# A change to a kernel

A Trainium2 kernel in raw Bass. Each change is traced through the code before it is run; then its result is given, and at the end why.

## The inputs

From the reference program:

~~~python
kernel_name = 'mk_xattn_ffn_d1_seqx_r4_ca4cc9'
~~~

The reference program's inputs, by name, type and shape:

~~~text
x: float32 [2, 512, 256]
ctx_1024: float32 [2, 1024, 256]
L0_xattn_W_Q: float32 [256, 256]
L0_xattn_b_Q: float32 [256]
L0_xattn_W_K: float32 [256, 256]
L0_xattn_b_K: float32 [256]
L0_xattn_W_V: float32 [256, 256]
L0_xattn_b_V: float32 [256]
L0_xattn_W_O: float32 [256, 256]
L0_xattn_b_O: float32 [256]
L0_ffn_router_w: float32 [8, 256]
L0_ffn_router_bias: float32 [8]
L0_ffn_sw1: float32 [256, 512]
L0_ffn_sw3: float32 [256, 512]
L0_ffn_sw2: float32 [512, 256]
L0_ffn_ew1: float32 [8, 256, 256]
L0_ffn_ew2: float32 [8, 256, 256]
~~~

## The kernel

This version passes the check below. Parts that the changes do not touch are left out, as marked.

~~~python
from contextlib import ExitStack
import concourse.bass as bass
from concourse import mybir
F32 = mybir.dt.float32
F32R = mybir.dt.float32r
BF16 = mybir.dt.bfloat16
I32 = mybir.dt.int32
ALU = mybir.AluOpType
ACT = mybir.ActivationFunctionType
AX = mybir.AxisListType
P = 128
B, S, T, D = 2, 512, 1024, 256
NH, DK = 16, 16
NE, HS = 8, 512
HT = HS // P
N = 512
KT = D // P
GH = 4
NG = B * NH // GH
HG = NH // GH
QT = S // P
KP = T // P // 2
UG = GH * KP
NU = NG * UG
# ... lines 25 to 31 left out
DVE_ENDS = 6
# ... lines 33 to 35 left out
SLOTS = 3
PR = 8
EARLY = NE
NTL = EARLY + NE + 9
XW = D + 1
XV = 8
NQ = (NTL + 1) // 2
SHARED = EARLY // 2
# ... lines 44 to 47 left out
def xattn_ffn(nc, x, ctxT, wqT, wkT, wvT, woP, smalls, bias_rows, sw1, sw3, sw2, ew1, ew2, out):
# ... lines 49 to 60 left out
    def around_unit(n):
        todo = []
        if n >= 4:
            q = n // 4 - 1
            if q < NU // 4:
                todo += [("pv", q, n % 4 // 2, n % 2)]
        big, r = n // UG, n % UG
        if r == 11 and big + 1 < NG:
            todo += [("negmax", big + 1)]
        g = big - 1
# ... lines 71 to 77 stand in the diff
            if g == DVE_ENDS and r == 12:
                todo += [("norm", g)]
        g = big - 2
        if 0 <= g < DVE_ENDS:
            if r == 5:
                todo += [("sums", g)]
# ... lines 84 to 95 stand in the diff
        if r == 5:
            todo += [("var2", 0)]
        if r == 9:
            todo += [("norm2", 0)]
        if r == 12:
            todo += [("xpose2", 0)]
# ... lines 102 to 108 stand in the diff
    steps = [("stats", 0), ("rstd", 0), ("split", 0), ("split", 1), ("norm1", 0), ("split", 2), ("split", 3)]
    steps += [("job", 0), ("job", 1), ("job", 2), ("mid", 0), ("mid", 1), ("mid", 2), ("job", 3), ("mid", 3)]
    steps += [("job", 4), ("mid", 4), ("split", 4), ("job", 5), ("mid", 5), ("stats", 1), ("rstd", 1)]
    steps += [("job", 6), ("mid", 6), ("job", 7), ("mid", 7), ("norm1", 1), ("job", 8), ("job", 9)]
    steps += [("split", 5), ("split", 6), ("job", 10)]
    beside_max = {0: [11], 2: [12, 13], 4: [14], 6: [15], 8: [16], 10: [17], 12: [18], 13: [19],
                  15: [20], 17: [21], 19: [22], 21: [23]}
    for m in range(LEAD):
        steps.append(("max", m))
        steps += [("job", n) for n in beside_max.get(m, [])]
        if m == 3:
            steps += [("mid", 12), ("mid", 13)]
        if m == UG + 1:
            steps.append(("negmax", 0))
    steps.append(("clear",))
    for n in range(NU + 6):
        if n < NU:
# ... lines 126 to 148 stand in the diff
        return D * len(tiles_of(q))
    ring_at = {}
# ... lines 151 to 165 stand in the diff
        if st[0] == "unit":
            for i in range(2):
                tile_at[("score", st[1], i)] = len(tile_at)
        if st[0] == "negmax" and st[1] or st[0] == "sums" and st[1] < DVE_ENDS:
            tile_at[st] = len(tile_at)
    ALL_TILES = len(tile_at)
    def tiles_upto(n):
        return tile_at[("score", n, 1)] + 1
    NSW = 6
# ... lines 175 to 184 left out
    with ExitStack() as ctx:
        def sb(name, shape, dt):
            return ctx.enter_context(nc.sbuf_tensor(name, shape, dt))
        def sem(name):
            return ctx.enter_context(nc.semaphore(name))
        psum = ctx.enter_context(nc.psum_tensor("psum", [P, 8, N], F32))
        bank = [psum[:, i, :] for i in range(8)]
# ... lines 192 to 195 left out
        SWH = sb("SWH", [P, NSW, 1024], F32R)
        WH = sb("WH", [P, 10, N], F32R)
        XT = sb("XT", [P, 8, N], F32R)
        PB = sb("PB", [P, PR, 2 * N], F32)
        VA = sb("VA", [P, B, 8, NH, DK + 1], F32)
        S2 = sb("S2", [P, 4, 1024], F32R)
        slots = [(t[:, i:i + 2, :], t[:, i + 2:i + 4, :]) for t, i in ((EWT, 12), (S2, 0), (EWT, 8))]
        QS = [q.rearrange("p a b -> p (a b)").rearrange("p (j t) -> p j t", j=GH) for q, _ in slots]
        KS = [k.rearrange("p a b -> p (a b)").rearrange("p (j t) -> p j t", j=GH) for _, k in slots]
        RAW = sb("RAW", [P, 2, N], F32)
        TMP = sb("TMP", [P, 3, N], F32)
# ... lines 207 to 214 left out
        ident = sb("ident", [P, P], F32)
# ... lines 216 to 227 left out
        nhl = sb("nhl", [P, 2, QT, 2, GH], F32R)
        rs = sb("rs", [P, 8, 8], F32)
        desc = sb("desc", [P, NE], F32)
# ... lines 231 to 236 stand in the diff
        rsum_hl = sb("rsum_hl", [P, 2, GH * N // P], F32R)
        xnf = sb("xn", [P, 8 * XW], F32)
        xnw = xnf[:, :].rearrange("p (t c) -> p t c", c=XW)
        xn = xnw[:, :, 0:D]
        nrow = xnf[0:2 * GH, 6 * XW:6 * XW + N]
        wraw = PB[:, 4:6, :].rearrange("p a b -> p (a b)").rearrange("p (w k n) -> p w k n", w=4, k=KT)
        woraw = PB[:, 6, :].rearrange("p (g n) -> p g n", g=HG)
# ... lines 244 to 246 left out
        wo_hl = [WH[:, 6 + 2 * i:8 + 2 * i, :].rearrange("p a b -> p (a b)").rearrange("p (g n) -> p g n", g=HG)
                 for i in range(2)]
        xt_hl = [XT[:, 4 * i:4 * i + 4, :].rearrange("p (k b) n -> p k b n", b=2) for i in range(2)]
        U = [TMP[:, 0, :], TMP[:, 1, :]]
        RC = TMP[:, 2, :]
        kq_sum = U
        ao = [[WH[:, 2 * i + u, :] for u in range(2)] for i in range(3)] + [[XT[:, 1, :], XT[:, 3, :]]]
        hid = [[t[:, 2 * i + u, :] for u in range(2)] for t in (QS[1], KS[1]) for i in range(2)]
# ... lines 255 to 271 left out
        before = sb("before", [P, NE, NE], F32)
# ... lines 273 to 323 left out
        ring_full = sem("ring_full")
# ... lines 325 to 327 left out
        exp_done = sem("exp_done")
        pv_done = sem("pv_done")
        u_ready = sem("u_ready")
        a_hi = sem("a_hi")
        a_lo = sem("a_lo")
# ... lines 333 to 337 left out
        su_loaded = sem("su_loaded")
        su_recip = sem("su_recip")
# ... lines 340 to 343 left out
        rc_scaled = sem("rc_scaled")
        rc_ready = sem("rc_ready")
# ... lines 346 to 352 stand in the diff
        order_consts = sem("order_consts")
        both_ready = sem("both_ready")
# ... lines 355 to 360 left out
        x_sorted = [sem(f"x_sorted{b}") for b in range(B)]
        xs_loaded = [sem(f"xs_loaded{i}") for i in range(len(LOADS))]
# ... lines 363 to 368 stand in the diff
        x_lo = sem("x_lo")
        h_done = sem("h_done")
# ... lines 371 to 373 left out
        h_lo = sem("h_lo")
# ... lines 375 to 377 left out
        def ring_bank(st, i=0):
            return bank[4 + 2 * (ring_at[st] % 2) + i]
        def slot_empty(st):
            return ring_empty[ring_at[st] % 2]
# ... lines 382 to 388 stand in the diff
            return 16 * (2 if kq_jobs[c][:3] == ("K", 1, 0) else 1)
        def ys_count(q):
# ... lines 391 to 393 left out
        def wait_first_bias(eng):
            eng.wait_ge(*freed(("negmax", 0)))
# ... lines 396 to 401 left out
        def _(sp):
# ... lines 403 to 417 left out
            def store_parts(c):
                kind, b, m, tb = kq_jobs[c]
# ... lines 420 to 431 left out
            def fill_first_stack(c):
                kind, b, m, tb = kq_jobs[c]
# ... lines 434 to 446 left out
            def load_stack(g):
                b, hg, s = g // HG, g % HG, g % SLOTS
# ... lines 449 to 469 left out
                    sp.wait_ge(exp_done, tile_at[("negmax", g)] + 1)
# ... lines 471 to 497 left out
            def sums_out(g):
                sp.wait_ge(u_ready, g + 1)
                if g:
                    sp.wait_ge(su_recip, g)
                sp.dma_start(sums16[:, :], U[g % 2][DK::32, :]).then_inc(su_loaded, 16)
            def sums_in(g):
                sp.wait_ge(su_split, g + 1)
                if g:
                    done = ("sums", g - 1)
                    sp.wait_ge(*((scores_done, tile_at[done] + 1) if done in tile_at else (ring_full, ring_at[done] + 1)))
                for i in range(2):
                    sp.dma_start(raw(RU[DK + i::32, :]), raw(rsum_hl[:, i, :])).then_inc(ru_loaded, 16)
            def copy_x(b):
                sp.wait_ge(xn_ready, 12 + 4 * b)
                sp.wait_ge(pv_done, 4 * HG * KP * (b + 1))
                dst = xq[b].rearrange("p (t c) -> p t c", c=XW)
                sp.dma_start(dst[:, :, 0:D], xn[:, 4 * b:4 * b + 4, :]).then_inc(x_copied[b], 16)
# ... lines 515 to 529 left out
            for g in range(NG):
# ... lines 531 to 538 left out
                if g:
                    sums_out(g - 1)
                if g + 1 < NG:
                    load_bias(g + 1)
                if g:
# ... lines 544 to 551 stand in the diff
            for i in range(3, len(LOADS)):
                load_xs(i)
            ot = out.rearrange("(b p t) d -> p b t d", b=B, p=P)
            for b in range(B):
                last = NQ if b else SHARED + NE // 2
                for q in range(last - YR, last):
                    sp.wait_ge(ys_stored[q % YR], ys_count(q))
                if b:
                    sp.wait_ge(combined, 4)
# ... lines 561 to 564 left out
                for i in range(2):
                    sp.wait_ge(combined, 4 * b + 2 * i + 2)
# ... lines 567 to 570 left out
        def _(pool):
            pool.memset(exp_in[:, :], 0.0).then_inc(exp_zero, 1)
# ... lines 573 to 592 left out
            pool.tensor_scalar(identr[:, :], ident[:, :], 1.0, 1.0, ALU.mult, ALU.mult).then_inc(consts_r, 1)
            pool.tensor_scalar(selr[:, :], sel[:, :], 1.0, 1.0, ALU.mult, ALU.mult).then_inc(consts_r, 1)
            pool.memset(VA[:, :, :, :, DK:DK + 1], 1.0).then_inc(consts, 1)
# ... lines 596 to 624 left out
                    pool.wait_ge(scores_done, tile_at[("negmax", g - 2)] + 1)
# ... lines 626 to 691 left out
            pool.tensor_scalar(rows128[:, :], column[:, NE:2 * NE + 1], float(P), 0.0, ALU.mult, ALU.add).then_inc(order_consts, 1)
            for g in range(NG):
                for c in chunks_last[g - 1] if g else ():
                    split_chunk(c)
                if g == NG - 3:
                    pool.wait_ge(pv_done, 4 * HG * KP)
# ... lines 698 to 701 left out
                if g >= 2:
                    pool.wait_ge(exp_done, tile_at[("sums", g - 2)] + 1)
                    pool.tensor_tensor(RC, U[g % 2], RC, ALU.mult).then_inc(rc_scaled, 1)
                    pool.wait_ge(rc_scaled, g - 1)
                    hg = (g - 2) % HG
                    pool.tensor_scalar(RC, RC, bv_sb[:, hg:hg + 1], None, ALU.add).then_inc(rc_ready, 1)
# ... lines 708 to 711 left out
                if g >= 2:
                    pool.wait_ge(a_hi, g - 1)
                    pool.tensor_tensor(ao[(g - 2) % HG][1], RC, raw(ao[(g - 2) % HG][0]), ALU.subtract)\
                        .then_inc(a_lo, 1)
# ... lines 716 to 730 left out
            def scatter_y(q):
                pool.wait_ge(y_out, q + 1)
                for j, i in enumerate(tiles_of(q)):
                    pool.indirect_dma_start(ys_d, bass.IndirectOffsetOnAxis(sidx[:, i:i + 1], 0),
                                            ys[q % YR][:, j * D:(j + 1) * D], None).then_inc(ys_stored[q % YR], 16)
            sort_x(0)
            pool.wait_ge(pv_done, 4 * NG * KP)
            write_ids(xq[1], 1, 1)
# ... lines 739 to 747 stand in the diff
            def split_high(i):
                it = splits[i]
# ... lines 750 to 756 left out
            def job(n):
                kind, b, m, tb = jobs[n]
                if kind == "T":
                    act.wait_ge(jobs_done, n + 1)
                    act.activation(xt_hl[0][:, m, b, :], bank[n % 4][:, :], ACT.Copy).then_inc(xt_hi, 1)
# ... lines 762 to 784 left out
            def unit(n):
# ... lines 786 to 793 left out
                for i in range(2):
                    t = tile_at[("score", n, i)]
                    act.wait_ge(scores_done, t + 1)
                    act.activation(PB[:, n % PR, i * N:(i + 1) * N], bank[t % 3], ACT.Exp,
# ... lines 798 to 805 stand in the diff
                    act.wait_ge(pv_done, 4 * (NU // 4 - 1))
                e = HT * tb + k
                if e >= 4:
                    act.wait_ge(ht_ready, e - 3)
                act.activation(PB[:, e % 4, N:], h_bank(p, 0), ACT.Silu).then_inc(g_ready, 1)
            def group(kind, q):
                w = width(q)
                if kind == "tx":
# ... lines 814 to 816 left out
                    act.activation(xb[q % 2][0][:, 0:w], bank[0][:, 0:w], ACT.Copy).then_inc(x_hi, 1)
                elif kind == "th":
# ... lines 819 to 821 left out
                    act.activation(hs[q % 2][:, 0:w], bank[1][:, 0:w], ACT.Gelu).then_inc(gelu_done, 1)
                elif kind == "tt":
# ... lines 824 to 826 left out
                    act.activation(hb[q % 2][0][:, 0:w], bank[2][:, 0:w], ACT.Copy).then_inc(h_hi, 1)
                else:
                    act.wait_ge(y_done, q + 1)
# ... lines 830 to 837 stand in the diff
            for st in steps:
                if st[0] == "split":
# ... lines 840 to 844 left out
                elif st[0] == "evac" and st[1] < DVE_ENDS:
# ... lines 846 to 852 left out
                    act.activation(U[g % 2], acc, ACT.Copy).then_inc(u_ready, 1)
                elif st[0] == "norm" and st[1] < DVE_ENDS:
# ... lines 855 to 858 left out
                    if g == HG:
                        act.wait_ge(ring_full, ring_at[("oproj", 0)] + 1)
                    act.activation(ao[g % HG][0], RC, ACT.Copy).then_inc(a_hi, 1)
                elif st[0] == "sums" and st[1] < DVE_ENDS:
                    g = st[1]
                    act.wait_ge(scores_done, tile_at[st] + 1)
                    if g:
                        act.wait_ge(a_lo, g)
                    act.activation(RC, bank[tile_at[st] % 3], ACT.Copy).then_inc(exp_done, 1)
                elif st[0] == "negmax":
                    g = st[1]
                    if g == 0:
                        act.wait_ge(ring_full, ring_at[st] + 1)
                        act.activation(nrow, ring_bank(st)[0:2 * GH, :], ACT.Copy).then_inc(slot_empty(st), 1)
# ... lines 873 to 879 left out
                    act.activation(nrow, bank[t % 3][0:2 * GH, :], ACT.Copy).then_inc(exp_done, 1)
                elif st[0] == "xpose2":
                    b = st[1]
                    act.wait_ge(ring_full, ring_at[st] + 1)
                    for i in range(2):
                        act.activation(xt_hl[0][:, i, b, :], ring_bank(st, i), ACT.Copy).then_inc(t2_hi, 1)
                elif st[0] == "router":
                    b = st[1]
# ... lines 888 to 895 stand in the diff
                    group(*st)
        @block.vector
        def _(dve):
            chain = [0]
            def link(ins):
                chain[0] += 1
                ins.then_inc(dve_chain, 1)
                dve.wait_ge(dve_chain, chain[0])
            def variances(b):
                ts = slice(4 * b, 4 * b + 4)
                for t in range(4 * b, 4 * b + 4):
                    last = dve.bn_aggr(mv[:, t, :], stats[:, t, :])
# ... lines 908 to 915 left out
            def normalise(t):
                dve.tensor_scalar(xn[:, t, :], x_sb[:, t, :], mv[:, t, 0:1], rstd[:, t:t + 1],
                                  ALU.subtract, ALU.mult).then_inc(xn_ready, 1)
# ... lines 919 to 929 left out
            def job(n):
                kind, b, m, tb = jobs[n]
# ... lines 932 to 945 left out
            def route(st):
# ... lines 947 to 953 left out
                ring_wait(st)
# ... lines 955 to 957 left out
                dve.tensor_copy(rs[:, 0, 0:1], lg[:, 0, 0:1]).then_inc(slot_empty(st), 1)
# ... lines 959 to 963 left out
            def choose(b, k):
                if b == 0 and k == 0:
                    dve.wait_ge(pv_done, 4 * HG * KP)
# ... lines 967 to 980 left out
            def gates(b):
# ... lines 982 to 993 left out
                link(dve.tensor_tensor(both, both, bc(col(7)), ALU.mult))
                link(dve.tensor_tensor(dst, prod, both, ALU.add))
                flat = dst.rearrange("p t e -> p (t e)")
                link(dve.tensor_tensor(work[b][:, 0:64].rearrange("p (k n) -> p k n", k=2), chosen(b), twice(flat), ALU.mult))
                link(dve.tensor_reduce(gk[:, b].rearrange("p k t -> p (k t)"),
                                       work[b][:, 0:64].rearrange("p (k e) -> p k e", e=NE), AX.X, ALU.add))
            def chosen(b):
# ... lines 1001 to 1014 stand in the diff
                elif e == HT:
                    dve.wait_ge(ring_full, ring_at[("y", 0)] + 1)
                link(dve.tensor_copy(hi, gt))
                dve.tensor_tensor(lo, gt, raw(hi), ALU.subtract).then_inc(ht_ready, 1)
            def add_y(tb, half):
                if half:
                    ring_wait(("y", tb))
                else:
                    dve.wait_ge(y_half, tb + 1)
                for t in range(2 * half, 2 * half + 2):
# ... lines 1025 to 1031 stand in the diff
                    link(last)
            last1 = lambda v, n: v.rearrange("p (a o) -> p a o", o=1).broadcast_to([P, v.shape[1], n])
            mid1 = lambda v, n: v.rearrange("p (o a) -> p o a", o=1).broadcast_to([P, n, v.shape[1]])
# ... lines 1035 to 1039 left out
            def totals(b):
                ring_wait(("rank", b))
                rk = work[b][:, 344:384]
                dve.tensor_copy(rk, ring_bank(("rank", b))[:, 0:40]).then_inc(slot_empty(("rank", b)), 1)
                dve.wait_ge(*freed(("rank", b)))
# ... lines 1045 to 1055 left out
            def place_early(part):
# ... lines 1057 to 1060 left out
                if part == 0:
                    dve.wait_ge(order_consts, 14)
                    count, _ = totals(0)
# ... lines 1064 to 1071 left out
                else:
                    rank = w[:, 344:376].rearrange("p (t e) -> p t e", e=NE)
# ... lines 1074 to 1085 left out
            def place_late(part):
                w = work[1]
                tiles, first, ends = spots(1)
                count, jump = w[:, 512:520], w[:, 520:528]
                base, grid = cube(1, 480, 4, NE), cube(1, 568, 4, NE)
                if part == 0:
                    total, rank = totals(1)
# ... lines 1093 to 1101 left out
            def experts(b):
# ... lines 1103 to 1120 left out
            def combine(b, t):
                dve.wait_ge(yk_loaded[t], 16 * (b + 1))
                dst = x_sb[:, 4 * b + t, :]
                for k in range(2):
                    last = dve.scalar_tensor_tensor(out=dst, in0=yk[:, t, k], scalar=gk[:, b, k, t:t + 1], in1=dst,
# ... lines 1126 to 1135 stand in the diff
                    hi, lo = xb[q % 2]
                    dve.tensor_tensor(lo[:, 0:w], bank[0][:, 0:w], raw(hi[:, 0:w]), ALU.subtract).then_inc(x_lo, 1)
                else:
                    dve.wait_ge(h_hi, q + 1)
                    hi, lo = hb[q % 2]
                    dve.tensor_tensor(lo[:, 0:w], bank[2][:, 0:w], raw(hi[:, 0:w]), ALU.subtract).then_inc(h_lo, 1)
            def ring_wait(st):
                dve.wait_ge(ring_full, ring_at[st] + 1)
            def maxima(m):
# ... lines 1145 to 1147 left out
                ring_wait(("max", m))
                k0 = 4 + 2 * (ring_at[("max", m)] % 2)
                dve.tensor_reduce(negm[:, g % 2, r // QT, r % QT:r % QT + 1],
                                  psum[:, k0:k0 + 2, :].rearrange("p a n -> p (a n)"), AX.X, ALU.max, negate=True)\
                   .then_inc(slot_empty(("max", m)), 1)
# ... lines 1153 to 1158 left out
            for st in steps:
# ... lines 1160 to 1166 left out
                elif st[0] == "stats":
                    dve.wait_ge(ld_x[st[1]], 16)
                    for t in range(4 * st[1], 4 * st[1] + 4):
                        last = dve.bn_stats(stats[:, t, :], x_sb[:, t, :])
# ... lines 1171 to 1176 left out
                elif st[0] == "stats2":
                    b, t = st[1:]
                    dve.wait_ge(*freed(("oproj", b)))
# ... lines 1180 to 1182 left out
                elif st[0] == "norm2":
                    b = st[1]
                    if b == 1:
                        dve.wait_ge(bias_loaded[(NG - 1) % 2], 64 * (NG // 2))
# ... lines 1187 to 1189 left out
                elif st[0] == "evac" and st[1] >= DVE_ENDS:
                    g = st[1]
                    dve.wait_ge(pv_done, 4 * (g + 1) * KP)
                    dve.wait_ge(rc_ready, g - 1)
# ... lines 1194 to 1200 stand in the diff
                    dve.scalar_tensor_tensor(out=ao[g % HG][1], in0=RC, scalar=bias, in1=raw(ao[g % HG][0]),
                                             op0=ALU.add, op1=ALU.subtract).then_inc(a_lo, 1)
                elif st[0] == "xpose2":
                    b = st[1]
                    ring_wait(st)
                    xt_low(0, b, ring_bank(st, 0))
                    xt_low(1, b, ring_bank(st, 1)).then_inc(slot_empty(st), 1)
                elif st[0] == "router":
                    route(st)
                elif st[0] == "max":
                    maxima(st[1])
                elif st[0] == "unit" and st[2] is not None:
# ... lines 1213 to 1228 stand in the diff
                        dve.tensor_tensor(rsum_hl[:, 1], rsum16[:, :], raw(rsum_hl[:, 0]), ALU.subtract)\
                            .then_inc(su_split, 1)
                elif st[0] == "oproj":
                    b = st[1]
                    dve.wait_ge(bo_added, 8)
                    ring_wait(st)
                    for i in range(2):
                        t = 4 * b + 2 * i
                        dst = x_sb[:, t:t + 2, :]
# ... lines 1238 to 1245 stand in the diff
                    choose(*st[1:])
                elif st[0] == "place":
                    (place_late if st[1] else place_early)(st[2])
                elif st[0] == "experts":
                    experts(st[1])
                elif st[0] == "gates":
# ... lines 1252 to 1258 stand in the diff
            def product(dst, a_hl, b_hl, first=True, last=True):
                for i, (u, v) in enumerate(((0, 0), (0, 1), (1, 0))):
                    r = pe.matmul(dst, a_hl[u], b_hl[v], start=first and i == 0, stop=last and i == 2)
                return r
            def job(n):
                kind, b, m, tb = jobs[n]
                o = bank[n % 4]
# ... lines 1266 to 1272 left out
                elif kind == "K":
                    pe.wait_ge(w_lo, 1)
                    pe.wait_ge(ctx_lo[b], tb + 1)
# ... lines 1276 to 1286 left out
                else:
                    pe.wait_ge(w_lo, 3)
                    pe.wait_ge(ctx_lo[b], 1 if m < 2 else 2)
                    for t in range(2):
                        c0 = (2 * m + t) % 4 * P
# ... lines 1292 to 1295 left out
            def hidden_part(p, i, kt):
                tb, k = pairs[p]
                w, c0 = SWH[:, 2 * i + kt, :], k * P
                return product(h_bank(p, i), [w[:, u * N + c0:u * N + c0 + P] for u in range(2)],
                               [v[:, kt, tb, :] for v in xt_hl], kt == 0, kt == KT - 1)
            def ring_wait(st):
                if ring_at[st] >= 2:
                    pe.wait_ge(slot_empty(st), ring_at[st] // 2)
            def tile_wait(t):
                if t < 3:
                    pe.wait_ge(job_free[t], job_frees(t, NJ))
                else:
                    pe.wait_ge(exp_done, t - 2)
# ... lines 1309 to 1339 left out
            def group(kind, q):
                ts = tiles_of(q)
                if kind == "tx":
# ... lines 1343 to 1346 left out
                    load_experts(q)
                    for i, (lo, hi) in enumerate(LOADS):
# ... lines 1349 to 1355 stand in the diff
                        for kt in range(KT):
                            c0 = j * D + kt * P
                            r = pe.transpose(bank[0][:, c0:c0 + P], rows_of(i, i + 1)[:, 0, kt * P:(kt + 1) * P], ident[:, :])
                    r.then_inc(x_turned, 1)
                elif kind == "th":
# ... lines 1361 to 1365 left out
                    for j, i in enumerate(ts):
                        for kt in range(KT):
                            c0 = j * D + kt * P
                            r = product(bank[1][:, j * D:(j + 1) * D], [x[:, c0:c0 + P] for x in xb[q % 2]],
                                        weights(i, 0, kt), kt == 0, kt == KT - 1)
                    r.then_inc(h_done, 1)
# ... lines 1372 to 1378 stand in the diff
                        r = pe.transpose(bank[2][:, c * P:(c + 1) * P], hs[q % 2][:, c * P:(c + 1) * P], ident[:, :])
                    r.then_inc(h_turned, 1)
                else:
                    pe.wait_ge(h_lo, q + 1)
                    if q:
                        pe.wait_ge(y_out, q)
                    for j, i in enumerate(ts):
                        for kt in range(KT):
                            c0 = j * D + kt * P
# ... lines 1388 to 1394 left out
            for st in steps:
                if st[0] == "job":
                    job(st[1])
                elif st[0] == "unit":
# ... lines 1399 to 1404 left out
                    if m is not None:
                        if m % UG == 0:
                            stack_wait(m // UG)
                        ring_wait(("max", m))
                        maxima(m, 1)
                    score(n, 1)
                    if m is not None:
                        maxima(m, 0).then_inc(ring_full, 1)
                elif st[0] == "max":
# ... lines 1414 to 1416 left out
                    ring_wait(st)
                    maxima(m, 1)
                    maxima(m, 0).then_inc(ring_full, 1)
                elif st[0] == "negmax":
# ... lines 1421 to 1424 left out
                    else:
                        ring_wait(st)
# ... lines 1427 to 1429 left out
                    for qt in range(QT):
                        last = pe.matmul(o[0:2 * GH, qt * P:(qt + 1) * P],
                                         nhl[:, g % 2, qt].rearrange("p c j -> p (c j)"), identr[:, :],
                                         start=True, stop=True)
                    last.then_inc(turned, 1)
                elif st[0] == "pv":
# ... lines 1436 to 1438 left out
                    if kk == 0 and ch == 0:
                        pe.wait_ge(exp_done, tiles_upto(4 * q + 3))
                        if kp == 0:
                            if g:
                                pe.wait_ge(u_ready, g)
                            else:
                                pe.wait_ge(acc_zero, 1)
                    b, hg = g // HG, g % HG
                    for j in range(GH):
                        last = pe.matmul(acc[32 * j:32 * j + DK + 1, cols], VA[:, b, kp + KP * kk, GH * hg + j, :],
                                         PB[:, (4 * q + j) % PR, kk * N:(kk + 1) * N][:, cols],
                                         start=(kp == kk == ch == 0), stop=(kp == KP - 1 and kk == ch == 1))
# ... lines 1451 to 1456 stand in the diff
                    else:
                        ring_wait(st)
# ... lines 1459 to 1481 stand in the diff
                    b = st[1]
                    pe.wait_ge(xn_ready, 8 + 4 * b + 4)
                    ring_wait(st)
                    for i in range(2):
                        for t in range(4):
                            r = pe.transpose(ring_bank(st, i)[:, t * P:(t + 1) * P],
                                             xn[:, 4 * b + t, i * P:(i + 1) * P], ident[:, :])
                    r.then_inc(ring_full, 1)
                elif st[0] == "logits":
                    b, t = st[1:]
                    if t == 0:
                        pe.wait_ge(rw_split, 1)
                        pe.wait_ge(*freed(("xpose2", b)))
                        ring_wait(("router", b))
# ... lines 1496 to 1499 left out
                    if t == 3:
                        r.then_inc(ring_full, 1)
                elif st[0] == "h_mm":
                    p = st[1]
                    ring_wait(("h", p))
                    for i in range(2):
                        for kt in range(KT):
                            r = hidden_part(p, i, kt)
                    r.then_inc(ring_full, 1)
# ... lines 1509 to 1524 stand in the diff
                        ring_wait(("y", tb))
                        pe.wait_ge(ht_ready, HT * tb + HT)
                    o = ring_bank(("y", tb), t // 2)[:, (t % 2) * D:(t % 2 + 1) * D]
                    for i in range(HT):
                        w, c0 = SWH[:, 4 + i // 2, :], (i % 2) * D
                        r = product(o, [h[:, t * P:(t + 1) * P] for h in hid[i]],
                                    [w[:, u * N + c0:u * N + c0 + D] for u in range(2)], i == 0, i == HT - 1)
                    if t == 1:
# ... lines 1533 to 1538 stand in the diff
                    pe.wait_ge(order_consts, 14)
                    pe.wait_ge(both_ready, b + 1)
                    o = ring_bank(st)
# ... lines 1542 to 1547 left out
                    r.then_inc(ring_full, 1)
# ... lines 1549 to 1553 left out
def kernel(**inputs):
# ... lines 1555 to 1586 left out
    for name, v in data.items():
        v = _np.ascontiguousarray(v)
        arrays[f"in_{name}_dram"] = v
        args.append(nc.dram_tensor(f"in_{name}_dram", v.shape, _mybir.dt.from_np(v.dtype), kind="ExternalInput").ap())
    args.append(nc.dram_tensor("out_0_dram", (B * S, D), F32, kind="ExternalOutput").ap())
# ... lines 1592 to 1594 left out
~~~

## The check

Each version is built for the chip and then run in the instruction-level simulator with its race detector on. The run must end, and the outputs must be finite and agree with the reference within bounds. A version can fail by a data race, a semaphore race, a deadlock, NaN or inf, wrong values, a read of memory that it has not written, or a refusal by the build. The simulator fills memory that was never written with NaN and refuses most reads of bytes that still belong to an earlier tile. The race detector takes semaphore waits and drains, with what follows from them, as order. Queue order serves between TensorE's matmuls and transposes, except in the row-tile case below; on another engine it does not order a compute instruction's write after an earlier compute instruction's read, whatever the distance. It also counts as data races, when nothing orders them, two engines on one PSUM bank and 32-partition quadrant, reads included; two matmuls from different row tiles of one tiling mode into one bank and quadrant; and two Pool instructions in which different Q7 cores both read or both write the same 16 partitions, the cores being counted from each operand's start partition. A wait on an engine's compute instruction covers its earlier compute instructions. Most reads of SBUF or PSUM bytes last written under another tensor's name are refused, padding included.

## Change 1, to the kernel above

~~~diff
--- before.py
+++ after.py
@@ -71,7 +71,7 @@
         if 0 <= g < NG:
             if r == 3:
                 todo += [("evac", g)]
-            if r == (11 if g < DVE_ENDS else 6 if g < NG - 1 else 5):
+            if r == (11 if g < DVE_ENDS else 6) and g < NG - 1:
                 todo += [("recip", g)]
             if g == DVE_ENDS and r == 11:
                 todo += [("sums", g)]
@@ -84,12 +84,10 @@
             if r == 9:
                 todo += [("norm", g)]
         if n == (HG + 1) * UG + 13:
-            todo += [("oproj_part", 0), ("oproj", 0)]
-        if n == NU + 4:
-            todo += [("h", 0)]
+            todo += [("oproj_part", 0, i // 2, i % 2) for i in range(2 * HG - 2)] + [("oproj", 0)]
         i = n - (NG - 1) * UG - H_FIRST
         if 0 <= i < 8:
-            todo += [("h_part", i // 4, i % 4 // KT, i % KT)]
+            todo += [("h_part", 0, i // KT, i % KT) if i < 4 else ("oproj_part", 1, i // 2 - 2, i % 2)]
         r = n - (NG - 2) * UG
         if 1 <= r <= 4:
             todo += [("stats2", 0, r - 1)]
@@ -102,7 +100,7 @@
         if 14 <= r <= 17:
             todo += [("logits", 0, r - 14)]
         for at, kind in ((18, ("router", 0)), (20, ("choose", 0, 0)), (20, ("choose", 0, 1)), (22, ("rank", 0)),
-                         (23, ("place", 0, 0)), (23, ("place", 0, 1)), (24, ("experts", 0)), (29, ("gates", 0))):
+                         (23, ("place", 0, 0)), (23, ("place", 0, 1)), (29, ("experts", 0)), (30, ("gates", 0))):
             if r == at:
                 todo += [kind]
         return todo
@@ -126,23 +124,33 @@
             steps.append(("unit", n, n + LEAD if n + LEAD < NU else None))
         steps += around_unit(n)
     pairs = [(tb, k) for tb in range(2) for k in range(HT)]
-    later = [("h_part", i // 4, i % 4 // KT, i % KT) for i in range(8, 16)]
-    steps += later[:4] + [("h", 1)] + later[4:] + [("h", 2), ("sums", NG - 1), ("norm", NG - 1), ("oproj_part", 1)]
-    steps += [("h", 3), ("oproj", 1), ("tx", 0), ("y", 0, 0)] + [("stats2", 1, t) for t in range(4)] + [("th", 0)]
-    steps += [("var2", 1), ("tx", 1), ("y", 0, 1), ("y", 0, 2), ("norm2", 1), ("y", 0, 3), ("add_y", 0, 0)]
-    steps += [("add_y", 0, 1), ("xpose2", 1), ("tt", 0), ("th", 1), ("tx", 2), ("exp_table",)]
-    steps += [("logits", 1, t) for t in range(4)] + [("router", 1), ("ty", 0), ("tt", 1), ("choose", 1, 0), ("th", 2)]
-    steps += [("choose", 1, 1), ("tx", 3), ("rank", 1), ("place", 1, 0), ("ty", 1), ("place", 1, 1), ("h_mm", 4)]
-    steps += [("th", 3), ("tt", 2), ("experts", 1), ("h_mm", 5), ("h", 4), ("ty", 2), ("tt", 3), ("h_mm", 6), ("h", 5)]
-    steps += [("h_mm", 7), ("h", 6), ("tx", 4), ("h", 7), ("ty", 3), ("tx", 5), ("th", 4), ("gates", 1)]
+    steps += [("oproj_part", 1, 2, 0), ("turn_sums",), ("recip", NG - 1), ("oproj_part", 1, 2, 1), ("sums", NG - 1)]
+    steps += [("h", 0), ("norm", NG - 1), ("h_up", 0), ("h_lo", 0), ("h_part", 1, 0, 0), ("h_part", 1, 0, 1)]
+    steps += [("h_part", 1, 1, 0), ("oproj", 1), ("h_part", 1, 1, 1), ("h", 1), ("h_part", 2, 0, 0), ("h_part", 2, 0, 1)]
+    steps += [("stats2", 1, t) for t in range(4)] + [("var2", 1), ("h_part", 2, 1, 0), ("tx", 0), ("tx_lo", 0)]
+    steps += [("h_part", 2, 1, 1), ("h", 2), ("h_up", 1), ("gelu_table",), ("th", 0), ("norm2", 1), ("tx", 1)]
+    steps += [("tx_lo", 1), ("tt", 0), ("h_up", 2), ("xpose2", 1), ("th", 1), ("tt_lo", 0), ("tx", 2), ("h_lo", 1)]
+    steps += [("exp_table",)] + [("logits", 1, t) for t in range(4)] + [("router", 1), ("silu_table",), ("ty", 0)]
+    steps += [("tt", 1), ("h_part", 3, 0, 0), ("h_part", 3, 0, 1), ("h_part", 3, 1, 0), ("h_part", 3, 1, 1)]
+    steps += [("choose", 1, 0), ("choose", 1, 1), ("tx_lo", 2), ("tt_lo", 1), ("rank", 1), ("h", 3), ("gelu_table",)]
+    steps += [("th", 2), ("place", 1, 0), ("place", 1, 1), ("ty", 1), ("h_up", 3), ("tx", 3), ("tx_lo", 3), ("tt", 2)]
+    steps += [("tt_lo", 2), ("silu_table",), ("h_mm", 4), ("h", 4), ("gelu_table",), ("h_lo", 2), ("h_lo", 3), ("th", 3)]
+    steps += [("ty", 2), ("y", 0, 0), ("h_up", 4), ("y", 0, 1), ("experts", 1), ("tt", 3), ("add_y", 0, 0), ("tt_lo", 3)]
+    steps += [("y", 0, 2), ("y", 0, 3), ("silu_table",), ("ty", 3), ("add_y", 0, 1), ("h_lo", 4), ("gates", 1)]
+    steps += [("h_mm", 5), ("h", 5), ("tx", 4), ("gelu_table",), ("tx_lo", 4), ("h_up", 5), ("tx", 5), ("th", 4)]
+    steps += [("tx_lo", 5), ("h_lo", 5)]
     for q in range(6, NQ + 3):
         for kind, r in (("tx", q), ("th", q - 1), ("tt", q - 2), ("ty", q - 3)):
             if SHARED <= r < NQ:
                 steps.append((kind, r))
+                if kind in ("tx", "tt"):
+                    steps.append((kind + "_lo", r))
         if 0 <= q - NQ + 1 < 4:
             steps.append(("combine", 0, q - NQ + 1))
-    steps += [("y", 1, 0), ("y", 1, 1), ("y", 1, 2), ("y", 1, 3), ("add_y", 1, 0), ("add_y", 1, 1)]
-    steps += [("combine", 1, t) for t in range(4)]
+    steps.append(("silu_table",))
+    steps += [("h_mm", 6), ("h", 6), ("h_up", 6), ("h_lo", 6), ("h_mm", 7), ("h", 7), ("h_up", 7), ("h_lo", 7)]
+    steps += [("y_part", k) for k in range(HT)] + [("combine", 1, 0), ("combine", 1, 1), ("add_y", 1, 0)]
+    steps += [("combine", 1, 2), ("combine", 1, 3), ("add_y", 1, 1)]
     def tiles_of(q):
         return range(2 * q, min(2 * q + 2, NTL))
     def width(q):
@@ -151,15 +159,17 @@
     for st in steps:
         if st[0] == "unit" and st[2] is not None:
             ring_at[("max", st[2])] = len(ring_at)
-        if st[0] in ("max", "oproj", "xpose2", "rank") or st == ("negmax", 0) or st[0] == "h_mm":
+        if st[0] in ("max", "xpose2", "rank") or st == ("negmax", 0) or st[0] == "h_mm":
             ring_at[("h", st[1]) if st[0] == "h_mm" else st] = len(ring_at)
-        if st[0] == "sums" and st[1] >= DVE_ENDS:
+        if st[0] == "oproj_part" and st[2:] == (0, 0):
+            ring_at[("oproj", st[1])] = len(ring_at)
+        if st[0] == "sums" and DVE_ENDS <= st[1] < NG - 1:
             ring_at[st] = len(ring_at)
-        if st[0] == "y" and st[2] == 3:
-            ring_at[("y", st[1])] = len(ring_at)
-        if st[0] == "logits" and st[2] == 3:
+        if st == ("y", 0, 0) or st == ("y_part", 0):
+            ring_at[("y", 0 if st[0] == "y" else 1)] = len(ring_at)
+        if st[0] == "logits" and st[2] == 0:
             ring_at[("router", st[1])] = len(ring_at)
-        if st[0] == "h_part" and st[1] < 2 and st[2:] == (1, 1):
+        if st[0] == "h_part" and st[1] != 1 and st[2:] == (1, 1):
             ring_at[("h", st[1])] = len(ring_at)
     tile_at = {}
     for st in steps:
@@ -231,6 +241,7 @@
         one_rows = sb("one_rows", [P, 4], F32)
         one_col = sb("one_col", [P, 1], F32)
         exp_in = sb("exp_in", [P, 1], F32)
+        table_out = sb("table_out", [P, 12], F32)
         mhalf = sb("mhalf", [P, 4], F32)
         sums16 = sb("sums16", [P, GH * N // P], F32)
         rsum16 = sb("rsum16", [P, GH * N // P], F32)
@@ -346,7 +357,7 @@
         exp_zero = sem("exp_zero")
         rt_exp = sem("rt_exp")
         h_full = sem("h_full")
-        h_free = [sem(f"h_free{i}") for i in range(2)]
+        h_free = sem("h_free")
         g_ready = sem("g_ready")
         ht_ready = sem("ht_ready")
         stored = sem("stored")
@@ -363,6 +374,9 @@
         ys_stored = [sem(f"ys_stored{i}") for i in range(YR)]
         yk_loaded = [sem(f"yk_loaded{i}") for i in range(4)]
         combined = sem("combined")
+        sums_turned = sem("sums_turned")
+        sums_spread = sem("sums_spread")
+        sums_read = sem("sums_read")
         y_half = sem("y_half")
         x_turned = sem("x_turned")
         x_hi = sem("x_hi")
@@ -382,7 +396,7 @@
         def freed(st):
             return ring_empty[ring_at[st] % 2], ring_at[st] // 2 + 1
         def h_bank(p, i):
-            return bank[2 * (p % 2) + i] if 2 <= p < HT else ring_bank(("h", p), i)
+            return bank[2 + i] if p == 1 else ring_bank(("h", p), i)
         def stack_count(g):
             return 16 * (3 * TERMS * (g // SLOTS + 1) + 2 * (g // SLOTS) + (2 if g % SLOTS else TERMS))
         def store_count(c):
@@ -544,8 +558,6 @@
                     sums_in(g - 1)
                 for c in chunks_last[g]:
                     load_chunk(c)
-            sums_out(NG - 1)
-            sums_in(NG - 1)
             for i in range(3):
                 load_xs(i)
             copy_x(1)
@@ -739,9 +751,8 @@
             guess_rstd(4, slice(4, 8))
             pool.wait_ge(xn_ready, 16)
             write_ids(xnf[:, 4 * XW:], 1, 0)
-            scatter_y(0)
             sort_x(1)
-            for q in range(1, NQ):
+            for q in range(NQ):
                 scatter_y(q)
         @block.scalar
         def _(act):
@@ -798,8 +809,8 @@
                                    scale=DK ** -0.5).then_inc(exp_done, 1)
             def hidden(p):
                 tb, k = pairs[p]
-                if 2 <= p < HT:
-                    act.wait_ge(h_full, p - 1)
+                if p == 1:
+                    act.wait_ge(h_full, 1)
                 else:
                     act.wait_ge(ring_full, ring_at[("h", p)] + 1)
                 if p == 0:
@@ -830,8 +841,13 @@
                     if q >= YR:
                         act.wait_ge(ys_stored[q % YR], ys_count(q - YR))
                     act.activation(ys[q % YR][:, 0:w], bank[3][:, 0:w], ACT.Copy).then_inc(y_out, 1)
+            tables = {"exp_table": ACT.Exp, "gelu_table": ACT.Gelu, "silu_table": ACT.Silu}
+            warmed = iter(range(12))
+            def load_table(kind):
+                i = next(warmed)
+                act.activation(table_out[:, i:i + 1], exp_in[:, :], tables[kind])
             act.wait_ge(exp_zero, 1)
-            act.activation(exp_in[:, :], exp_in[:, :], ACT.Exp)
+            load_table("exp_table")
             act.wait_ge(one_sum, 1)
             act.activation(KS[0][:, :, :].rearrange("p j t -> p (j t)"), one_col[:, 0:1].broadcast_to([P, GH * N]),
                            ACT.Copy).then_inc(ks_init, 1)
@@ -888,8 +904,8 @@
                     act.wait_ge(rt_logits, b + 1)
                     act.activation(rt[b][:, 1], rt[b][:, 0], ACT.Exp, scale=-1.0)\
                        .then_inc(rt_exp, 1)
-                elif st[0] == "exp_table":
-                    act.activation(exp_in[:, :], exp_in[:, :], ACT.Exp)
+                elif st[0] in tables:
+                    load_table(st[0])
                 elif st[0] == "h":
                     hidden(st[1])
                 elif st[0] in ("tx", "th", "tt", "ty"):
@@ -1001,14 +1017,16 @@
                 return work[b][:, 6 * 4 * NE:8 * 4 * NE].rearrange("p (k n) -> p k n", k=2)
             def twice(v):
                 return v.rearrange("p (o n) -> p o n", o=1).broadcast_to([P, 2, v.shape[1]])
-            def hidden(p):
+            def hidden(kind, p):
                 tb, k = pairs[p]
                 e = HT * tb + k
                 gt = PB[:, e % 4, N:]
                 hi, lo = hid[k]
-                dve.wait_ge(g_ready, e + 1)
-                emptied, count = (h_free[p % 2], 1) if 2 <= p < HT else freed(("h", p))
-                dve.tensor_tensor(gt, gt, h_bank(p, 1), ALU.mult).then_inc(emptied, 1)
+                emptied, count = (h_free, 1) if p == 1 else freed(("h", p))
+                if kind == "h_up":
+                    dve.wait_ge(g_ready, e + 1)
+                    dve.tensor_tensor(gt, gt, h_bank(p, 1), ALU.mult).then_inc(emptied, 1)
+                    return
                 dve.wait_ge(emptied, count)
                 if e == 0:
                     dve.wait_ge(scores_done, ALL_TILES)
@@ -1025,7 +1043,9 @@
                     src = ring_bank(("y", tb), half)[:, (t % 2) * D:(t % 2 + 1) * D]
                     dst = x_sb[:, 4 * tb + t, :]
                     last = dve.tensor_tensor(dst, src, dst, ALU.add)
-                if half:
+                if tb:
+                    last.then_inc(combined, 2)
+                elif half:
                     last.then_inc(slot_empty(("y", tb)), 1)
                     dve.wait_ge(*freed(("y", tb)))
                 else:
@@ -1126,10 +1146,13 @@
                                                     op0=ALU.mult, op1=ALU.add)
                     if k == 0:
                         link(last)
-                last.then_inc(combined, 1)
+                if b:
+                    link(last)
+                else:
+                    last.then_inc(combined, 1)
             def group(kind, q):
                 w = width(q)
-                if kind == "tx":
+                if kind == "tx_lo":
                     dve.wait_ge(x_hi, q + 1)
                     i, last = tiles_of(q)[0], tiles_of(q)[-1] + 1
                     dve.tensor_tensor(sidx[:, i:last], rows_of(i, last)[:, :, D], spare[:, i:last], ALU.max)
@@ -1194,7 +1217,7 @@
                     dve.tensor_copy(U[g % 2], acc).then_inc(u_ready, 1)
                 elif st[0] == "norm" and st[1] >= DVE_ENDS:
                     g = st[1]
-                    dve.wait_ge(*freed(("sums", g)))
+                    dve.wait_ge(*(freed(("sums", g)) if g < NG - 1 else (sums_read, 1)))
                     bias = bv_sb[:, g % HG:g % HG + 1]
                     dve.tensor_scalar(ao[g % HG][0], RC, bias, None, ALU.add).then_inc(a_hi, 1)
                     dve.wait_ge(a_hi, g + 1)
@@ -1213,16 +1236,26 @@
                     maxima(st[2])
                 elif st[0] == "sums" and st[1] >= DVE_ENDS:
                     g = st[1]
-                    ring_wait(st)
                     dve.wait_ge(a_lo, g)
-                    dve.tensor_tensor(RC, ring_bank(st), U[g % 2], ALU.mult).then_inc(slot_empty(st), 1)
+                    if g < NG - 1:
+                        ring_wait(st)
+                        dve.tensor_tensor(RC, ring_bank(st), U[g % 2], ALU.mult).then_inc(slot_empty(st), 1)
+                    else:
+                        dve.wait_ge(sums_spread, 1)
+                        dve.tensor_tensor(RC, bank[1], U[g % 2], ALU.mult).then_inc(sums_read, 1)
                 elif st[0] == "recip":
                     g = st[1]
-                    dve.wait_ge(su_loaded, 16 * (g + 1))
                     if g:
                         dve.wait_ge(su_split, g)
-                    dve.reciprocal(rsum16[:, :], sums16[:, :]).then_inc(su_recip, 1)
-                    if g >= DVE_ENDS:
+                    if g < NG - 1:
+                        dve.wait_ge(su_loaded, 16 * (g + 1))
+                        dve.reciprocal(rsum16[:, :], sums16[:, :]).then_inc(su_recip, 1)
+                    else:
+                        dve.wait_ge(sums_turned, 1)
+                        link(dve.reciprocal(rsum16[:, :], bank[0][:, DK::32]))
+                        dve.wait_ge(a_lo, g)
+                        dve.tensor_copy(RC.rearrange("p (j i) -> p j i", i=32), last1(rsum16, 32)).then_inc(su_recip, 1)
+                    if DVE_ENDS <= g < NG - 1:
                         dve.wait_ge(su_recip, g + 1)
                         dve.wait_ge(ru_loaded, 32 * g)
                         link(dve.tensor_copy(rsum_hl[:, 0], rsum16[:, :]))
@@ -1238,8 +1271,8 @@
                         src = ring_bank(st, i).rearrange("p (t n) -> p t n", t=2)
                         last = dve.tensor_tensor(dst, src, dst, ALU.add)
                     last.then_inc(slot_empty(st), 1)
-                elif st[0] == "h":
-                    hidden(st[1])
+                elif st[0] in ("h_up", "h_lo"):
+                    hidden(*st)
                 elif st[0] == "add_y":
                     add_y(*st[1:])
                 elif st[0] == "choose":
@@ -1252,7 +1285,7 @@
                     gates(st[1])
                 elif st[0] == "combine":
                     combine(*st[1:])
-                elif st[0] in ("tx", "tt"):
+                elif st[0] in ("tx_lo", "tt_lo"):
                     group(*st)
         @block.tensor
         def _(pe):
@@ -1349,7 +1382,7 @@
                         if lo == ts[0]:
                             pe.wait_ge(xs_loaded[i], 16)
                     if q == 0:
-                        pe.wait_ge(h_free[0], 1)
+                        pe.wait_ge(sums_read, 1)
                     else:
                         pe.wait_ge(x_lo, q)
                     for j, i in enumerate(ts):
@@ -1372,7 +1405,7 @@
                 elif kind == "tt":
                     pe.wait_ge(gelu_done, q + 1)
                     if q == 0:
-                        pe.wait_ge(h_free[1], 1)
+                        pe.wait_ge(h_free, 1)
                     else:
                         pe.wait_ge(h_lo, q)
                     for c in range(2 * len(ts)):
@@ -1451,6 +1484,12 @@
                     last.then_inc(pv_done, 1)
                 elif st[0] == "sums":
                     g = st[1]
+                    if g == NG - 1:
+                        pe.wait_ge(su_recip, NG)
+                        for t in range(4):
+                            r = pe.transpose(bank[1][:, t * P:(t + 1) * P], RC[:, t * P:(t + 1) * P], ident[:, :])
+                        r.then_inc(sums_spread, 1)
+                        continue
                     if st in tile_at:
                         tile_wait(tile_at[st])
                         o, filled = bank[tile_at[st] % 3], scores_done
@@ -1459,23 +1498,24 @@
                         o, filled = ring_bank(st), ring_full
                     pe.wait_ge(ru_loaded, 32 * (g + 1))
                     pe.matmul(o[:, :], selr[:, :], RU[:, :], start=True, stop=True).then_inc(filled, 1)
+                elif st[0] == "turn_sums":
+                    pe.wait_ge(exp_done, ALL_TILES)
+                    pe.wait_ge(u_ready, NG)
+                    for t in range(4):
+                        r = pe.transpose(bank[0][:, t * P:(t + 1) * P], U[(NG - 1) % 2][:, t * P:(t + 1) * P], ident[:, :])
+                    r.then_inc(sums_turned, 1)
                 elif st[0] in ("oproj_part", "oproj"):
-                    b = st[1]
-                    if st[0] == "oproj_part":
-                        groups = range(HG - 1)
+                    b, hg, banks = (*st[1:3], (st[3],)) if st[0] == "oproj_part" else (st[1], HG - 1, range(2))
+                    if st[2:] == (0, 0):
                         pe.wait_ge(pool_split, 1)
                         ring_wait(("oproj", b))
-                    else:
-                        groups = range(HG - 1, HG)
-                    pe.wait_ge(a_lo, HG * b + groups[-1] + 1)
-                    for i in range(2):
+                    pe.wait_ge(a_lo, HG * b + hg + 1)
+                    for i in banks:
                         o = ring_bank(("oproj", b), i)
                         for t in range(2):
                             t0 = (2 * i + t) * P
-                            for hg in groups:
-                                last = product(o[:, t * D:(t + 1) * D], [a[:, t0:t0 + P] for a in ao[hg]],
-                                               [w[:, hg, :] for w in wo_hl],
-                                               t == 0 and hg == 0, t == 1 and hg == HG - 1)
+                            last = product(o[:, t * D:(t + 1) * D], [a[:, t0:t0 + P] for a in ao[hg]],
+                                           [w[:, hg, :] for w in wo_hl], t == 0 and hg == 0, t == 1 and hg == HG - 1)
                     if st[0] == "oproj":
                         last.then_inc(ring_full, 1)
                 elif st[0] == "xpose2":
@@ -1509,16 +1549,16 @@
                 elif st[0] == "h_part":
                     p, i, kt = st[1:]
                     if (i, kt) == (0, 0):
-                        if p < 2:
+                        if p != 1:
                             ring_wait(("h", p))
+                        if p == 0:
                             pe.wait_ge(w_split, NSW)
-                        elif p == 2:
+                        elif p == 1:
                             pe.wait_ge(exp_done, ALL_TILES)
-                        else:
                             pe.wait_ge(u_ready, NG)
                     last = hidden_part(p, i, kt)
                     if (i, kt) == (1, 1):
-                        last.then_inc(ring_full if p < 2 else h_full, 1)
+                        last.then_inc(h_full if p == 1 else ring_full, 1)
                 elif st[0] == "y":
                     tb, t = st[1:]
                     if t == 0:
@@ -1533,6 +1573,19 @@
                         r.then_inc(y_half, 1)
                     elif t == 3:
                         r.then_inc(ring_full, 1)
+                elif st[0] == "y_part":
+                    i = st[1]
+                    if i == 0:
+                        ring_wait(("y", 1))
+                    pe.wait_ge(ht_ready, HT + i + 1)
+                    w, c0 = SWH[:, 4 + i // 2, :], (i % 2) * D
+                    for t in range(4):
+                        r = product(ring_bank(("y", 1), t // 2)[:, (t % 2) * D:(t % 2 + 1) * D],
+                                    [h[:, t * P:(t + 1) * P] for h in hid[i]],
+                                    [w[:, u * N + c0:u * N + c0 + D] for u in range(2)],
+                                    i == 0 and t % 2 == 0, i == HT - 1 and t % 2 == 1)
+                        if i == HT - 1 and t % 2:
+                            r.then_inc(ring_full if t == 3 else y_half, 1)
                 elif st[0] == "rank":
                     b = st[1]
                     ring_wait(st)
~~~

### Trace

1. The hunks, in order.
 - `around_unit`: `recip` for g=7 leaves the unit loop. `oproj_part` is split by (hg, bank). `("h", 0)` moves out, and four `h_part` steps become `oproj_part 1` steps. `experts 0` and `gates 0` move later.
 - Tail of `steps`: new order, with `turn_sums`, `h_up`/`h_lo`, `tx_lo`/`tt_lo`, three table steps and `y_part`.
 - `ring_at`: oproj and router take their index at the first part, y at t=0, h for p != 1. Sums 7 takes none.
 - New buffer `table_out` [P,12]. `h_free` becomes one semaphore. New semaphores: `sums_turned`, `sums_spread`, `sums_read`.
 - `h_bank`: only p=1 uses banks 2 and 3.
 - SP drops `sums_out(7)` and `sums_in(7)`. Pool scatters y 0 after `sort_x(1)`.
 - ACT: `hidden`, `load_table`. DVE: split `hidden`, `add_y`, `combine`, norm/sums/recip 7.
 - PE: waits for tx 0 and tt 0, transposes for `turn_sums` and sums 7, oproj parts, h parts, `y_part`.

2. Layout of the new reciprocal path. U[1] row 32j+16 holds the sums of head j. `turn_sums` transposes four 128-column blocks into bank 0, so column 128t+32j+16 holds head j of query block t. `bank[0][:, DK::32]` picks 16 columns, index 4t+j, matching `rsum16` [P,16]. RC column 32(4t+j)+i then equals that reciprocal. Transposing RC block t gives bank 1 row 32j+i, column 128t+q, which is the factor of head j and query q. Shapes and values agree for t=0, t=2 and t=3.

3. Ordering of that path. PE waits `exp_done` ALL_TILES, so ACT has finished banks 0 to 2, and `u_ready` 8, so U[1] is written. DVE waits `sums_turned` 1, links the reciprocal, waits `a_lo` 7 (the last use of RC by group 6) and increments `su_recip` to 8. PE waits `su_recip` 8, since seven earlier increments exist. DVE waits `sums_spread` before overwriting RC, and `norm 7` waits `sums_read` 1. Is `rsum16` still read by split 6? `su_split` 7 closes that.

4. Legality. The transposes take fp32 SBUF input and `ident`, and write PSUM. The multiply has one PSUM input, bank 1. `last1(rsum16, 32)` passes the tensor itself instead of a slice; `tensor.rearrange` is a documented form, so no refusal follows from the lines.

5. Fixed banks afterwards. `h_part 1` writes banks 2 and 3 after `u_ready` 8, so the accumulator is evacuated. tx 0 writes bank 0 after `sums_read`, which follows DVE's linked read. th 0 writes bank 1 after the same wait on PE. tt 0 waits `h_free` 1, incremented by `h_up 1` after `g_ready` 2; both the ACT read of bank 2 and the DVE read of bank 3 are complete. No bank collision remains in these banks.

6. Ring indices against fill order. With r for h 0, the tail gives h0=r, oproj1=r+1, h2=r+2, xpose2=r+3, router=r+4, h3=r+5, rank=r+6, h4=r+7, y0=r+8, h5=r+9, h6=r+10, h7=r+11, y1=r+12. Increments of `ring_full` come in this order, because oproj 1 ends before `h_part 2` starts. Could sums 6, at n=123, fall between the oproj parts? H_FIRST is in left-out lines; all eight parts must fit by n=133, so it is at most 14, and nothing printed places them before 123.

7. Ring emptying. h2 needs `h_up 0`, xpose2 needs DVE oproj 1, router needs `h_up 2`, and h3 needs DVE xpose2. Rank needs route, h4 needs `h_up 3`, y0 needs `totals(1)` in place 1, and h5 needs `h_up 4`. h6 needs `add_y 0 1`, h7 needs `h_up 5`, and y1 needs `h_up 6`. Each precedes its consumer in the step list.

8. Cross-engine order in the tail. DVE `tx_lo 0` waits for ACT tx 0, which precedes ACT h 2. `tx_lo 1` needs PE th 0, then tx 1, with ACT th 0 before tx 1. PE ty 1 needs `tt_lo 1`, queued before DVE's place 1. place 1 needs PE rank, whose predecessors need only `tt_lo 0` and earlier DVE work. y 0 0 needs `ht_ready` 4, after `h_lo 3`. No cycle appears.

9. Gate buffers. `h 4` writes PB slot 0 after `ht_ready` 1, `h 5` after 2, `h 6` after 3 and `h 7` after 4. The `h_lo` order is 0 to 7, and each waits the emptied count of its own `h_up`. `h_lo 4` overwrites `hid[0]` only after `ring_full` for y0, which follows y 0 3 on PE.

10. `oproj_part` and `y_part`. In each bank only the t-even first product starts the group; by the Trainium skill's PSUM page this clears the bank's written bits, so the odd half overwrites and later groups add. `y_part` increments `y_half` to 2 at t=1 and `ring_full` at t=3. `oproj 1` waits `a_lo` 8. xpose2 1 rewrites XT[1] and XT[3], the last `ao`, only after PE has issued it behind oproj 1.

11. Output. `combine 1` now ends in `link`, then `add_y 1` adds and increments `combined` by 2, giving 6 and 8, the values SP awaits. The skill's overview says compute semaphores go by 1; whether an increment of 2 is refused is not shown, though the Bass call takes a value. An increment on the later add covers the earlier tile.

12. Tables. One initial load plus gelu, exp, silu, gelu, silu, gelu, silu, gelu, silu makes 10 of 12 columns. `exp_in` is zeroed under `exp_zero`, each load writes its own column, and `table_out` itself is 48 bytes per partition.

13. Removed SP waits. `load_xs(0..2)` no longer follows `u_ready` 8 and `su_split` 8. Its waits and its destination are left out. `copy_x(1)` keeps its own `pv_done` wait. Pool's delayed `scatter_y(0)` needs place 1, which does not depend on a stored y tile.

14. Weighing. No fault is met on any printed line. The riskiest new access is the write of RC by `recip 7` with PE's transpose of it, closed by `a_lo` 7, `su_recip` 8 and `sums_spread` 1. Residual risk sits in the earlier `load_xs` and in the increment of 2. The forecast is a pass.

Verdict before the run: it passes the check (chance of passing: 69 in 100).

### Result

The version passed the check. It also gave the right result on a Trainium2 chip.

## Why change 1 passed

A near version failed with a data race:

~~~text
RaceCondition: Single-core race (core 0)
READ(exp_in) without proper synchronization with prior op WRITE(exp_in) which is Activation instruction #339, but this READ is only synchronized with Activation instructions through #336.
Prior Instruction I-1687 : ACT Activation out=[dt.float32@exp_in_set:[[1, 128], [1, 1]]] in=[dt.float32@exp_in_set:[[1, 128], [1, 1]], 0, 1, 0] func=ActivationFunctionType.Exp 
Current Instruction I-1690 : ACT Activation out=[dt.float32@exp_in_set:[[1, 128], [1, 1]]] in=[dt.float32@exp_in_set:[[1, 128], [1, 1]], 0, 1, 0] func=ActivationFunctionType.Silu 
~~~

From that version to this one:

~~~diff
--- before.py
+++ after.py
@@ -242,4 +242,5 @@
         one_col = sb("one_col", [P, 1], F32)
         exp_in = sb("exp_in", [P, 1], F32)
+        table_out = sb("table_out", [P, 12], F32)
         mhalf = sb("mhalf", [P, 4], F32)
         sums16 = sb("sums16", [P, GH * N // P], F32)
@@ -842,6 +843,10 @@
                     act.activation(ys[q % YR][:, 0:w], bank[3][:, 0:w], ACT.Copy).then_inc(y_out, 1)
             tables = {"exp_table": ACT.Exp, "gelu_table": ACT.Gelu, "silu_table": ACT.Silu}
+            warmed = iter(range(12))
+            def load_table(kind):
+                i = next(warmed)
+                act.activation(table_out[:, i:i + 1], exp_in[:, :], tables[kind])
             act.wait_ge(exp_zero, 1)
-            act.activation(exp_in[:, :], exp_in[:, :], ACT.Exp)
+            load_table("exp_table")
             act.wait_ge(one_sum, 1)
             act.activation(KS[0][:, :, :].rearrange("p j t -> p (j t)"), one_col[:, 0:1].broadcast_to([P, GH * N]),
@@ -901,5 +906,5 @@
                        .then_inc(rt_exp, 1)
                 elif st[0] in tables:
-                    act.activation(exp_in[:, :], exp_in[:, :], tables[st[0]])
+                    load_table(st[0])
                 elif st[0] == "h":
                     hidden(st[1])
~~~

The forced table loads are where this could most easily have broken. The near version ran them in place, `act.activation(exp_in[:, :], exp_in[:, :], tables[st[0]])`. Each load after the first therefore read what an earlier load wrote, and between the two that the message names nothing waited for that write.

The message names I-1687, the Exp load, and I-1690, the Silu load. These match `("exp_table",)` and `("silu_table",)`, with only logits and router 1 between them. The read was synchronized through Activation #336, while the write was #339.

The passing version writes `table_out[:, i:i + 1]`, a fresh column each time, and reads `exp_in`. Only Pool's memset writes `exp_in`, and `act.wait_ge(exp_zero, 1)` covers it. No load reads a load's result. Ten loads use columns 0 to 9 of 12, so no column is written twice.

The deciding rule is the message's: queue order on ScalarE does not order a read after an earlier write. The Trainium skill's VectorE page agrees, reporting stale same-engine reads, one of them a ScalarE accumulator output used as the next `scale`.

The kernel before the change also had two in-place Exp calls. They lay at the two ends of the program, and ACT's many waits in between likely covered the first write. The loaded values feed nothing else in the printed code, and the near version's behaviour on a chip is not shown.

The trace in hindsight. The forecast was right. Step 12 decided it: "each load writes its own column", with `exp_in` zeroed under `exp_zero`, and ten loads against twelve columns recount correctly. It never named the same-engine write-then-read that the column removes, and step 14 ranked the RC path as riskiest instead.

Step 6 rested on the left-out `H_FIRST`, and step 13 on the left-out waits of `load_xs`. The pass shows that neither broke the check. It also settles that `last.then_inc(combined, 2)` builds and that `last1(rsum16, 32)` is accepted.

To carry over. When a change adds dummy activations to force table loads, check whether one reads what an earlier one wrote on the same ScalarE queue without a wait; separate output columns and an input that only one awaited memset writes remove that dependency.
